# A change to a kernel

A Trainium2 kernel in raw Bass. Each change is traced through the code before it is run; then its result is given, and at the end why.

## The inputs

The reference program's inputs, by name, type and shape:

~~~text
L0_attn_hidden_states: float32 [4, 256, 512]
L0_attn_Wqkv: float32 [512, 544]
L0_attn_Wo: float32 [512, 512]
L0_ffn_router_w: float32 [512, 16]
L0_ffn_router_b: float32 [16]
L0_ffn_router_bias: float32 [16]
L0_ffn_ew1: float32 [16, 512, 128]
L0_ffn_eb1: float32 [16, 128]
L0_ffn_ew2: float32 [16, 512, 128]
L0_ffn_eb2: float32 [16, 128]
L0_ffn_ew3: float32 [16, 128, 512]
L0_ffn_eb3: float32 [16, 512]
L0_ffn_sw1: float32 [512, 256]
L0_ffn_sb1: float32 [256]
L0_ffn_sw2: float32 [512, 256]
L0_ffn_sb2: float32 [256]
L0_ffn_sw3: float32 [256, 512]
L0_ffn_sb3: float32 [512]
~~~

## The kernel

This version passes the check below. Parts that the changes do not touch are left out, as marked.

~~~python
from contextlib import ExitStack
import numpy as np
import concourse.bass as bass
from concourse import mybir
from concourse.alu_op_type import AluOpType as ALU
F32 = mybir.dt.float32
BF16 = mybir.dt.bfloat16
I32 = mybir.dt.int32
U32 = mybir.dt.uint32
ACT = mybir.ActivationFunctionType
AX_X = mybir.AxisListType.X
ds = bass.ds
P = 128
BATCH, SEQ, DIM = 4, 256, 512
TOKENS = BATCH * SEQ
NT = TOKENS // P
KC = DIM // P
E, GROUPS, INTER = 16, 4, 128
SHARED = 256
CHOICES = 2
JOBS = CHOICES * TOKENS // P + E - 1
JOBS_LEAST = CHOICES * TOKENS // P
ROWS_Y = CHOICES * TOKENS
EG = 4
FIRST = 6
AHEAD = 2
LEAD = 5
LAST = LEAD
BIASED = 3
DVE_TURNED = (5, 7)
EARLY = 2
JP = 32
HEADS, HD = 32, 16
QT = SEQ // P
NEG = -1e30
EPS = 1e-5
QPART = (0, 0, 0, 1, 1, 2)
KPART = (0, 1, 2, 0, 1, 0)
STEP = 16
STEPS = P // STEP - 1
SPREAD = len(QPART)
R_REST = SPREAD * HD
R_MAX = R_REST + 6 + QT * STEPS
ROWS = R_MAX + 3
# ... lines 45 to 50 stand in the diff
    parts, rest = [], a.astype(np.float64)
    for _ in range(3):
        bits = rest.astype(np.float32).view(np.uint32)
        bits = (bits + 0x7FFF + ((bits >> 16) & 1)) & np.uint32(0xFFFF0000)
        part = bits.astype(np.uint32).view(np.float32)
        parts.append(part)
        rest = rest - part
    return np.stack(parts)
def shape_constants():
    i = np.arange(P)
    const_f = np.zeros((P, C_END), np.float32)
    const_f[:, C_ID:C_ID + P] = np.eye(P)
    const_f[:, C_IOTA:C_IOTA + P] = i[None, :]
    const_f[:, C_PIDX] = i
    const_f[:, C_ROW:C_ROW + CHOICES * NT] = (np.arange(CHOICES * NT) * P - ROWS_Y)[None, :]
    part = np.concatenate([np.repeat(EPART, E), EPART])
    for n in range(2):
        const_f[0:GROWS, C_PART + n] = part > n
    const_b = np.zeros((P, B_END), np.float32)
    const_b[:, B_UP:B_UP + P] = i[:, None] < i[None, :]
    const_b[:, B_ONE:B_ONE + P] = 1.0
    const_b[:, B_ID:B_ID + P] = np.eye(P)
    const_b[:, B_MASK:B_MASK + P] = np.where(i[None, :] <= i[:, None], 0.0, NEG)
    for c in range(4):
        const_b[:, B_SEL + c * P:B_SEL + (c + 1) * P] = i[:, None] == (i // 32 * 32 + 2 * c + i % 2)[None, :]
    slopes = (2.0 ** (-2.0 ** (-(np.log2(HEADS) - 3)))) ** np.arange(1, HEADS + 1, dtype=np.float64)
    slopes = slopes.astype(np.float32).astype(np.float64)
    pos = np.arange(SEQ, dtype=np.float64)
    rows_q = np.concatenate([
        np.broadcast_to(bf16_parts(slopes)[:, :, None], (3, HEADS, SEQ)),
        bf16_parts(-slopes[:, None] * pos[None, :])])
    at = np.arange(SEQ)
    steps = [(t, n) for t in range(QT) for n in range(1, STEPS + 1)]
    step_q = np.stack([np.where((at // P == t) & (at % P // STEP < n), NEG, 0.0) for t, n in steps])
    step_k = np.stack([(at // P == t) & (at % P // STEP == n) for t, n in steps])
    rows_q = np.concatenate([rows_q, np.broadcast_to(step_q[:, None, :], (len(steps), HEADS, SEQ))]).astype(np.float32)
    rows_k = np.concatenate([np.tile(pos, (3, 1)), np.ones((3, SEQ)), step_k, np.ones((3, SEQ))])
    rows_k = np.repeat(rows_k[:, None, :], BATCH, 1).astype(np.float32)
    return {"const_f": const_f, "const_b": const_b, "rows_q": np.ascontiguousarray(rows_q), "rows_k": rows_k}
def build(nc, x_in, wqkv_in, wo_in, rw_in, rb_in, rbias_in, ew1, eb1, ew2, eb2, ew3, eb3,
          sw1, sb1, sw2, sb2, sw3, sb3, const_f, const_b, rows_q, rows_k, out):
    with ExitStack() as ctx:
# ... lines 93 to 95 left out
        def sem(name):
            if name not in sems:
                sems[name] = ctx.enter_context(nc.semaphore(name))
            return sems[name]
# ... lines 100 to 115 left out
        cf = sb("cf", [P, C_END])
# ... lines 117 to 126 left out
        hv = sb("hv", [P, NT, CHOICES])
# ... lines 128 to 130 left out
        ident = cf[:, C_ID:C_ID + P]
        iota = cf[:, C_IOTA:C_IOTA + P]
# ... lines 133 to 139 left out
        def view(kind, shape, dt=F32, at=None):
            n = int(np.prod(shape[1:]))
            words = n if dt != BF16 else (n + 1) // 2
            if at is None:
                at = used[kind]
                used[kind] += words
                assert used[kind] <= WORDS, (kind, used[kind])
            v = arena[0:shape[0], at:at + words]
            if dt != F32:
                v = v.bitcast(dt)
            if len(shape) == 2:
                return v
            names = "abcd"[:len(shape) - 1]
            return v.rearrange(f"p ({' '.join(names)}) -> p {' '.join(names)}",
                               **{c: s for c, s in zip(names, shape[1:])})
        xn = view("ffn", [P, NT, DIM])
        yg = view("ffn", [P, NT, CHOICES, DIM], at=0)
        xnT = view("ffn", [P, NT, KC, P])
        sg = view("ffn", [P, 2, SHARED])
        hh = view("ffn", [P, 2, SHARED])
        hT = view("ffn", [P, 2, SHARED])
        gateT = view("ffn", [GROWS, NT, P], BF16)
        hidden = (hT, hh)
        hj = view("ffn", [P, 2, P])
        early = used["ffn"]
        rowu = view("ffn", [P, JP], U32)
        rowl = view("ffn", [P, LAST], U32)
        listu = view("ffn", [P, JP], U32)
        xg_at = used["ffn"]
        xg = view("ffn", [P, 2, DIM])
        xgT = view("ffn", [P, 2, KC, P])
        onehot_p = view("ffn", [P, CHOICES * NT, P], BF16, at=xg_at)
        onehot_j = view("ffn", [P, CHOICES * NT, 2, JP], BF16, at=xg_at + CHOICES * NT * P // 2)
        jcmp = view("ffn", [E, JP, E], at=xg_at + CHOICES * NT * P // 2 + CHOICES * NT * JP)
        ysb = view("ffn", [P, 3, DIM])
        lgT = view("ffn", [P, 2 * P])
        lg = view("ffn", [P, NT, E])
        sc = view("ffn", [P, NT, E])
        t16 = view("ffn", [P, NT, E])
        red = view("ffn", [P, NT])
        gm8 = view("ffn", [P, NT, 8])
        gtop = view("ffn", [P, NT, 8])
# ... lines 182 to 188 stand in the diff
        taken = view("ffn", [P, NT, E], BF16)
# ... lines 190 to 201 stand in the diff
        ebj = view("ffn", [P, 2, JP])
        jex = view("ffn", [1, JP], I32)
        jm = view("ffn", [1, 1], I32)
        later = view("ffn", [1, E // EG - 1])
        need = view("ffn", [1, E // EG - 1], I32)
        qside = view("att", [P, 2, HEADS, SEQ], BF16)
        kT = view("att", [P, BATCH, SEQ], BF16)
        kp_at = used["att"]
        kp = view("att", [HD, 3, SEQ], BF16)
        odd = view("att", [P, SEQ])
        m3 = view("att", [P, HEADS, 3])
        nm = view("att", [P, QT, HEADS])
        mr = view("att", [QT * HEADS, P])
        mp = view("att", [QT * HEADS, 3, P], BF16)
        vv = view("att", [P, BATCH, QT, 2 * HD + 2])
        sums = (view("att", [P, SEQ], at=kp_at), view("att", [P, SEQ], at=used["att"]))
        kvT = view("att", [2 * HD, SEQ])
        used["att"] = max(used["att"], early)
        aT = [view("att", [P, KC, SEQ]) for _ in range(2)]
        xa = [a.rearrange("p c t -> p (c t)").rearrange("p (t d) -> p t d", t=QT) for a in aT[::-1]]
        xaT0 = view("att", [P, KC, SEQ])
        rest_of = xaT0[:, 0]
        inverse = xaT0[:, 1:3].rearrange("p c t -> p (c t)")[:, 0:3 * SEQ // 2].bitcast(BF16).rearrange("p (k t) -> p k t", k=3)
        pr_at = used["att"]
        pr = view("att", [P, 2, 2, 3 * 2 * P])
        xaT = (xaT0, view("att", [P, KC, SEQ], at=pr_at))
        rb = view("att", [P, 2, SEQ], at=pr_at + KC * SEQ)
        qp = view("att", [P, 3, KC, SEQ], BF16, at=pr_at + 2 * 3 * 2 * P)
        def pr_blocks(par, pair):
            return pr[:, par, pair, :].rearrange("p (n h q) -> p n h q", n=3, h=2)
        ps = ctx.enter_context(nc.psum_tensor("ps", [P, 8, 512], F32))
        PS_GU, PS_HT, PS_Y, PS_XT, PS_MISC = 0, 2, 3, 5, 7
        ps_logit = ps[:, PS_MISC, 0:256].rearrange("p (c j e) -> p j c e", c=2, j=NT // 2)[:, :, :, 0:E]
        ps_rank = ps[:, PS_MISC, 256:384].rearrange("p (t e) -> p t e", e=E)
        ps_count = ps[:, PS_MISC, 384:384 + E]
        ps_list = ps[:, PS_MISC, 416:416 + 2 * JP]
        PS_ST, PS_S, PS_O, PS_A = 0, 4, 6, 7
        def z_bank(t):
            return PS_HT if t == 7 else PS_Y + t % 2
        def bc(ap, shape):
            return ap.to_broadcast(shape)
# ... lines 243 to 267 left out
        def ffn_sp(f):
# ... lines 269 to 282 left out
            nc.sync.wait_ge(sem("jex"), f + 1)
            rest = nc.sync.value_load(jm[:], min_val=JOBS_LEAST // 2 - AHEAD, max_val=JOBS // 2 - AHEAD)
# ... lines 285 to 288 left out
            def y_rows(tiles):
                for t in tiles:
                    nc.sync.dma_start(yg[:, t], y_dram.rearrange("(c n) d -> n c d", c=CHOICES)[t * P:(t + 1) * P]).then_inc(sem(f"yg{t}"), 16)
# ... lines 292 to 302 left out
        def att_sp():
            sp = nc.sync
            def outs(b, items=range(len(ITEMS))):
                for n in items:
                    c = ITEMS[n]
                    sp.wait_ge(sem("parts"), len(ITEMS) * b + n + 1)
                    if c is None:
# ... lines 310 to 405 left out
                sp.dma_start(out[t * P:(t + 1) * P, :], x[:, t, :]).then_inc(sem("stored"), 16)
            sp.wait_ge(sem("stored"), 16 * NT)
        def bias_parts():
            pool = nc.gpsimd
            pool.wait_ge(sem("e3_in"), 16 * (len(EPART) + 1))
            pool.wait_ge(sem("cf_in"), 16)
            done = [0]
            def link(ins):
                done[0] += 1
                ins.then_inc(sem("e3"), 1)
                pool.wait_ge(sem("e3"), done[0])
            for n in range(2):
                link(pool.tensor_copy(e3x[:], e3f))
                link(pool.tensor_scalar(e3t, e3x[:], cf[0:GROWS, C_PART + n:C_PART + n + 1], None, ALU.mult))
                link(pool.tensor_tensor(e3f, e3f, e3t, ALU.subtract))
            link(pool.tensor_copy(e3x[:], e3f))
        def gate_parts(f):
            pool = nc.gpsimd
            done = [4 * f]
            def link(ins):
                done[0] += 1
                ins.then_inc(sem("gparts"), 1)
                pool.wait_ge(sem("gparts"), done[0])
            def part(n, count=1):
                return gparts[:, :, n * E:(n + count) * E].rearrange("p t (n e) -> p t n e", e=E)
            pool.wait_ge(sem("gate"), f + 1)
            for n in range(len(GPART)):
                pool.memset(gparts[:, :, len(GPART) * E + n], 1.0 if GPART[n] == 0 else 0.0)
            link(pool.tensor_copy(part(0, 3), bc(gate[:, :, None, :], [P, NT, 3, E])))
            link(pool.tensor_tensor(grest[:], gate[:], part(0)[:, :, 0, :], ALU.subtract))
            link(pool.tensor_copy(part(3, 2), bc(grest[:, :, None, :], [P, NT, 2, E])))
            link(pool.tensor_tensor(part(5)[:, :, 0, :], grest[:], part(3)[:, :, 0, :], ALU.subtract))
        def ln_rstd(f, n):
            nc.gpsimd.wait_ge(sem("var"), 2 * f + n + 1)
            at = slice(LN[f][n][0], LN[f][n][-1] + 1)
            nc.gpsimd.tensor_tensor(rstd[:, at], varE[:, at], neghalf[:, at], ALU.pow).then_inc(sem("rstd"), 1)
        def ffn_pool(f):
            pool = nc.gpsimd
            if f == 0:
                ln_rstd(0, 0)
# ... lines 446 to 453 stand in the diff
                if j >= 4:
                    pool.wait_ge(sem(f"xgt{f}"), j - 3 if j < 6 else j - 1)
                place, n = (xg_first[:, j - 2, :], j) if j in (2, 3) else (xg[:, j % 2, :], j % 2)
                pool.indirect_dma_start(place, None, xn_dram,
                                        bass.IndirectOffsetOnAxis(ap=listu[:, j:j + 1], axis=0)).then_inc(sem(f"xg{f}_{n}"), 16)
            def scatter(rows, buf, done):
                pool.indirect_dma_start(y_dram, bass.IndirectOffsetOnAxis(ap=rows, axis=0), ysb[:, buf, :], None,
                                        bounds_check=ROWS_Y - 1, oob_is_err=False).then_inc(sem(done), 16)
            def scatter_known(j):
# ... lines 463 to 468 stand in the diff
                scatter_known(j - LEAD)
            for i in range(JOBS_LEAST // 2 + 1, JOBS // 2 + 1):
                with pool.If_lt(pool.to_reg(i - 1 - AHEAD), pool.to_reg(rest)):
                    for j in (2 * i - 1, 2 * i):
                        gather(j)
                        scatter_known(j - LEAD)
            last = [pool.to_reg(2 * rest + k + 1) for k in range(LAST)]
            for k, done in enumerate(last):
                pool.wait_ge(sem("rowl"), f + 1)
                pool.wait_ge(sem(f"y_sb{f}"), done)
                par = k % 2
                if k == LAST - 1:
                    scatter(rowl[:, k:k + 1], 2, "y_end")
                else:
                    scatter(rowl[:, k:k + 1], par, f"y_out{f}_{par}")
        def att_rstd(b):
            nc.gpsimd.wait_ge(sem("a_var"), b + 1)
            nc.gpsimd.tensor_tensor(rstd[:, 2 * b:2 * b + 2], varE[:, 2 * b:2 * b + 2], neghalf[:, 0:2], ALU.pow).then_inc(sem("a_rstd"), 1)
        def att_pool():
            pool = nc.gpsimd
            def parts(b, n):
                c, i = ITEMS[n], len(ITEMS) * b + n
                r, low = (rb[:, i % 2], qp[:, :, c, :]) if c is not None else (rb[0:HD, i % 2], kp)
                pool.wait_ge(sem("rest"), i + 1)
                pool.tensor_copy(low[:, 1, :], r).then_inc(sem("part"), 1)
                pool.wait_ge(sem("part"), i + 1)
                pool.tensor_tensor(low[:, 2, :], r, low[:, 1, :], ALU.subtract).then_inc(sem("parts"), 1)
            att_rstd(0)
            att_rstd(1)
            pool.wait_ge(sem("comb"), NT // 2)
            pool.dma_start(qside[R_REST:R_MAX, 0], rows_q).then_inc(sem("rows_in"), 16)
            pool.dma_start(kT[R_REST:ROWS], rows_k).then_inc(sem("rows_in"), 16)
            for n in range(4):
                parts(0, n)
            att_rstd(2)
            parts(0, 4)
            for n in range(2):
                parts(1, n)
            att_rstd(3)
            parts(1, 2)
# ... lines 509 to 530 left out
            pool.memset(rw[:], 0.0).then_inc(sem("pool_set"), 1)
            pool.dma_start(cb[:], const_b).then_inc(sem("cb_in"), 16)
            pool.memset(neghalf[:], -0.5).then_inc(sem("pool_set"), 1)
            for g in range(1, E // EG):
                pool.memset(mark[:, g:g + 1], 0.0).then_inc(sem(f"ew_in{g}"), 1)
            pool.wait_ge(sem("pool_set"), 2)
            ffn_pool(0)
            att_pool()
            ffn_pool(1)
        def xn_bank(f, t):
            return (PS_XT if f == 0 else PS_S) + t % 2
        def xnT_copy(f, t):
            nc.scalar.wait_ge(sem("xt"), NT * f + t + 1)
            if f == 0 and t > DVE_TURNED[0]:
                nc.scalar.wait_ge(sem("xnT"), t)
            nc.scalar.copy(xnT[:, t].rearrange("p c q -> p (c q)"), ps[:, xn_bank(f, t), :]).then_inc(sem("xnT"), 1)
        def ffn_act(f):
            act = nc.scalar
            def shared_silu(t):
                act.wait_ge(sem("s_gu"), NT * f + t + 1)
                if f == 0 and t == 0:
                    act.wait_ge(sem("shb_in"), 32)
                act.activation(sg[:, t % 2, :], ps[:, PS_GU + t % 2, 0:SHARED], ACT.Silu, bias=shb[:, 0, t % 2:t % 2 + 1]).then_inc(sem("s_silu"), 1)
            if f == 1:
                shared_silu(0)
            for t in range(NT) if f == 0 else LN[1][-1]:
                if f == 1 or t not in DVE_TURNED:
                    xnT_copy(f, t)
            if f == 1:
                shared_silu(1)
            act.wait_ge(sem("lt"), f + 1)
            act.copy(lgT[:], ps[:, PS_XT, 0:2 * P]).then_inc(sem("lgT"), 1)
            act.wait_ge(sem("lg"), f + 1)
            act.activation(t16[:].rearrange("p t e -> p (t e)"), lg[:].rearrange("p t e -> p (t e)"), ACT.Exp).then_inc(sem("rexp"), 1)
            def shared(first, last):
                for t in range(first, last):
                    if t == 4 + f:
                        for n in range(2):
                            act.wait_ge(sem("gt"), 2 * f + n + 1)
                            act.copy(gateT[:, 4 * n:4 * n + 4, :].rearrange("e t q -> e (t q)"), ps[0:GROWS, PS_XT + n, :]).then_inc(sem("gateT"), 1)
                    if not (f == 1 and t < EARLY):
# ... lines 572 to 585 stand in the diff
                    act.wait_ge(sem(f"ew_in{g}"), counts[g - 1])
            def gather_copy(j, par):
                act.wait_ge(sem(f"xgt{f}"), j + 1)
                act.copy(xgT[:, par].rearrange("p c q -> p (c q)"), ps[:, PS_XT + par, :]).then_inc(sem(f"xgT{f}"), 1)
            def silu(j, par):
                act.wait_ge(sem(f"gu{f}"), j + 1)
                act.activation(sg[:, par, 0:INTER], ps[:, PS_GU + par, 0:P], ACT.Silu, bias=ebj[:, 0, ds(j, 1)]).then_inc(sem(f"silu{f}"), 1)
            def weights_copy(j, par, e):
                if not (type(j) is int and j < 2):
                    act.wait_ge(sem(f"gu{f}"), j - 1)
                act.copy(wj[:, par].rearrange("p c f -> p (c f)"), w12[:, ds(e, 1)].rearrange("p a c f -> p (a c f)")).then_inc(sem(f"wj{f}"), 1)
            weights_copy(0, 0, first[0])
            weights_copy(1, 1, first[1])
            act.wait_ge(sem("job_bias"), f + 1)
            act.copy(ebj[:].rearrange("p n j -> p (n j)"), ps[:, PS_HT, 0:2 * JP]).then_inc(sem("ebj"), 1)
            gather_copy(0, 0)
            gather_copy(1, 1)
            act.wait_ge(sem("ebj"), f + 1)
            silu(0, 0)
            gather_copy(2, 0)
            weights_copy(2, 0, first[2])
            def two_jobs(i):
                e3 = expert(2 * i + 3)
                silu(2 * i + 1, 1)
                gather_copy(2 * i + 3, 1)
                weights_copy(2 * i + 3, 1, e3)
                e4 = expert(2 * i + 4)
                silu(2 * i + 2, 0)
                gather_copy(2 * i + 4, 0)
                weights_copy(2 * i + 4, 0, e4)
            if f == 0:
                two_jobs(0)
                for g in range(1, E // EG):
                    act.wait_ge(sem(f"ew_in{g}"), 49)
            with act.Fori(1 - f, rest + 1) as i:
                two_jobs(i)
            silu(2 * rest + 3, 1)
            silu(2 * rest + 4, 0)
            shared(FIRST, NT)
        def att_act():
            act = nc.scalar
# ... lines 627 to 634 left out
            def item(b, n):
                c = ITEMS[n]
                if c is None:
# ... lines 638 to 696 left out
        def _(act):
            act.dma_start(cf[:], const_f).then_inc(sem("cf_in"), 16)
# ... lines 699 to 715 left out
        def ln_stats(f, n):
# ... lines 717 to 727 left out
            dve.tensor_scalar(varE[:, at], mv[:, at, 1], EPS, None, ALU.add).then_inc(sem("var"), 1)
        def ln_rows(f, t):
            dve = nc.vector
            dve.wait_ge(sem("rstd"), 2 * f + 1 + [t in tiles for tiles in LN[f]].index(True))
            dve.tensor_scalar(xn[:, t, :], x[:, t, :], mv[:, t, 0:1], rstd[:, t:t + 1],
                              ALU.subtract, ALU.mult).then_inc(sem("xn"), 1)
        def ffn_dve(f):
            dve = nc.vector
            count = [0]
            chain = sem(f"chain{f}")
            def link(ins):
                count[0] += 1
                ins.then_inc(chain, 1)
                dve.wait_ge(chain, count[0])
            def shared_h(t):
                dve.wait_ge(sem("s_silu"), NT * f + t + 1)
                if f == 0 and t == 0:
                    dve.wait_ge(sem("shb_in"), 32)
                if t >= 4:
                    dve.wait_ge(sem("s_z"), NT * f + 2 * (t // 2) - 2)
                dve.scalar_tensor_tensor(out=hidden[t // 2 % 2][:, t % 2, :], in0=ps[:, PS_GU + t % 2, SHARED:],
                                         scalar=shb[:, 1, t % 2:t % 2 + 1], in1=sg[:, t % 2, :],
                                         op0=ALU.add, op1=ALU.mult).then_inc(sem("s_h"), 1)
            if f == 0:
                ln_sums((0, 1))
                ln_sums((2, 3))
                ln_stats(0, 0)
                ln_sums((4, 5))
                ln_rows(0, 0)
                ln_rows(0, 1)
                ln_sums((6, 7))
                ln_stats(0, 1)
                for t in range(2, NT):
                    ln_rows(0, t)
                for t in DVE_TURNED:
                    dve.wait_ge(sem("xt"), t + 1)
                    dve.wait_ge(sem("xnT"), t)
                    dve.tensor_copy(xnT[:, t].rearrange("p c q -> p (c q)"), ps[:, xn_bank(0, t), :]).then_inc(sem("xnT"), 1)
            else:
                ln_stats(1, BATCH - 1)
                for t in LN[1][-1]:
                    ln_rows(1, t)
                shared_h(0)
                shared_h(1)
            def logits():
# ... lines 773 to 778 stand in the diff
                link(dve.tensor_reduce(red[:], lg[:], AX_X, ALU.max))
                dve.tensor_tensor(lg[:], lg[:], bc(red[:, :, None], [P, NT, E]), ALU.subtract).then_inc(sem("lg"), 1)
            def scores():
                dve.wait_ge(sem("rexp"), f + 1)
                link(dve.tensor_reduce(red[:], t16[:], AX_X, ALU.add))
                link(dve.reciprocal(red[:], red[:]))
# ... lines 785 to 791 stand in the diff
                link(ins)
                for t in range(NT):
# ... lines 794 to 803 stand in the diff
                                       sc[:].rearrange("p t (g j) -> p t g j", g=GROUPS),
                                       bc(keep[:, :, :, None], [P, NT, GROUPS, E // GROUPS]), ALU.add))
            def experts():
                for t in range(NT):
                    ins = dve.max(etop[:, t, :], t16[:, t, :])
                link(ins)
# ... lines 810 to 820 stand in the diff
                link(dve.tensor_tensor(lg[:], oh[:, 0], bc(etop[:, :, 0:1], [P, NT, E]), ALU.mult))
                dve.tensor_tensor(gate[:], lg[:], t16[:], ALU.add).then_inc(sem("gate"), 1)
            def weights_needed():
                link(dve.tensor_tensor(later[:], iota[0:1, EG:E:EG], bc(jexf[0:1, 4:5], [1, E // EG - 1]), ALU.is_le))
                dve.tensor_scalar(need[:], later[:], 48.0, 1.0, ALU.mult, ALU.add).then_inc(sem("need"), 1)
            def slots(between):
                dve.wait_ge(sem("rank"), f + 1)
# ... lines 828 to 868 stand in the diff
                link(dve.scalar_tensor_tensor(out=rowu[:], in0=ps_list[:, JP:], scalar=float(ROWS_Y), in1=listf[:], op0=ALU.add, op1=ALU.add))
                dve.tensor_scalar(listu[:], rowu[:], TOKENS - 1, None, ALU.bitwise_and).then_inc(sem("list"), 1)
            def jobs_of_experts():
                dve.tensor_scalar(of_job[:], jexf[:], cf[0:E, C_PIDX:C_PIDX + 1], None, ALU.is_equal).then_inc(sem("of_job"), 1)
            def shared_x(t):
                dve.wait_ge(sem("s_z"), NT * f + t + 1)
                dve.scalar_tensor_tensor(out=x[:, t, :], in0=ps[:, z_bank(t), :], scalar=0.5, in1=x[:, t, :],
                                         op0=ALU.mult, op1=ALU.add).then_inc(sem("s_x"), 1)
            def pairs_x(t):
                dve.wait_ge(sem(f"yg{t}"), 16 * (f + 1))
                if t < BIASED:
                    dve.wait_ge(sem("biased"), BIASED * f + t + 1)
                else:
                    dve.wait_ge(sem("s_x"), NT * f + t + 1)
                link(dve.scalar_tensor_tensor(out=x[:, t, :], in0=yg[:, t, 0, :], scalar=hv[:, t, 0:1], in1=x[:, t, :],
                                              op0=ALU.mult, op1=ALU.add))
                dve.scalar_tensor_tensor(out=x[:, t, :], in0=yg[:, t, 1, :], scalar=hv[:, t, 1:2], in1=x[:, t, :],
                                         op0=ALU.mult, op1=ALU.add).then_inc(sem("comb"), 1)
            def biases_x(t):
                dve.wait_ge(sem("c"), BIASED * f + t + 1)
                dve.wait_ge(sem("s_x"), NT * f + t + 1)
                dve.scalar_tensor_tensor(out=x[:, t, :], in0=ps[:, PS_XT + t % 2, :], scalar=0.5, in1=x[:, t, :],
                                         op0=ALU.mult, op1=ALU.add).then_inc(sem("biased"), 1)
            logits()
            scores()
            groups(lambda: None if f == 1 else shared_h(0))
            if f == 0:
                shared_h(1)
            experts()
            shared_h(2)
            if f == 1:
                shared_h(3)
            gates()
# ... lines 902 to 912 stand in the diff
                shared_h(5)
            shared_x(3)
            biases_x(0)
            biases_x(1)
            biases_x(2)
            shared_x(4)
            def gated(j, par):
                dve.wait_ge(sem(f"silu{f}"), j + 1)
                dve.scalar_tensor_tensor(out=hj[:, par, :], in0=ps[:, PS_GU + par, P:2 * P], scalar=ebj[:, 1, ds(j, 1)], in1=sg[:, par, 0:P],
                                         op0=ALU.add, op1=ALU.mult).then_inc(sem(f"h{f}"), 1)
            def rows_out(j, par, first=False):
                dve.wait_ge(sem(f"y{f}"), j + 1)
                if not first:
                    dve.wait_ge(sem(f"y_out{f}_{par}"), first_stores(j, par))
                dve.tensor_copy(ysb[:, par, :], ps[:, PS_Y + par, :]).then_inc(sem(f"y_sb{f}"), 1)
            def last_rows_out(j, par):
                dve.wait_ge(sem(f"y{f}"), j + 1)
                dve.tensor_copy(ysb[:, 2, :], ps[:, PS_Y + par, :]).then_inc(sem(f"y_sb{f}"), 1)
            def first_stores(j, par):
                return 8 * (j - par)
            dve.wait_ge(sem("jex"), f + 1)
            rest = dve.value_load(jm[:], min_val=JOBS_LEAST // 2 - AHEAD, max_val=JOBS // 2 - AHEAD)
            dve.tensor_copy(rowl[:], rowu[:, ds(2 * rest, LAST)]).then_inc(sem("rowl"), 1)
            dve.wait_ge(sem("ebj"), f + 1)
            gated(0, 0)
            gated(1, 1)
            rows_out(0, 0, first=True)
            gated(2, 0)
            rows_out(1, 1, first=True)
            gated(3, 1)
            rows_out(2, 0)
            with dve.Fori(0, rest) as i:
                gated(2 * i + 4, 0)
                rows_out(2 * i + 3, 1)
                gated(2 * i + 5, 1)
                rows_out(2 * i + 4, 0)
            gated(2 * rest + 4, 0)
            rows_out(2 * rest + 3, 1)
            last_rows_out(2 * rest + 4, 0)
            shared_x(5)
            shared_h(6)
# ... lines 954 to 970 left out
        def att_stats(b):
# ... lines 972 to 977 left out
            dve.tensor_scalar(varE[:, 2 * b:2 * b + 2], mv[:, 2 * b:2 * b + 2, 1], EPS, None, ALU.add).then_inc(sem("a_var"), 1)
        def att_norm(b):
# ... lines 980 to 983 left out
            for q in range(QT):
                t = QT * b + q
                dve.tensor_scalar(xa[b % 2][:, q, :], x[:, t, :], mv[:, t, 0:1], rstd[:, t:t + 1],
                                  ALU.subtract, ALU.mult).then_inc(sem("a_xn"), 1)
        def att_dve(pairs_x, shared_h, shared_x):
            dve = nc.vector
            link = link_a
            def rest(b, n):
# ... lines 992 to 994 left out
                if c is None:
                    dve.wait_ge(sem("kvT"), b + 1)
                    dve.scalar_tensor_tensor(out=rb[0:HD, i % 2], in0=kvT[0:HD, :], scalar=HD ** -0.5, in1=kp[:, 0, :],
                                             op0=ALU.mult, op1=ALU.subtract).then_inc(sem("rest"), 1)
                else:
                    dve.wait_ge(sem("q1"), KC * b + c + 1)
                    dve.tensor_tensor(rb[:, i % 2], ps[:, PS_ST + c, 0:SEQ], qp[:, 0, c, :], ALU.subtract).then_inc(sem("rest"), 1)
# ... lines 1002 to 1004 left out
            def maxima(b, h, bank):
                dve.wait_ge(sem("s_done"), HEADS * b + h + 1)
                dve.tensor_reduce(m3[:, h:h + 1, :], ps[:, bank, 0:3 * P].rearrange("p (n k) -> p n k", n=3),
                                  AX_X, ALU.max).then_inc(sem("s_max"), 1)
            def maxima_signed(b, half):
# ... lines 1010 to 1012 left out
                dve.tensor_scalar(nm[:, 0, hs], m3[:, hs, 0], -1.0, None, ALU.mult)
                dve.tensor_scalar(nm[:, 1, hs], m3[:, hs, 1], -1.0, None, ALU.mult).then_inc(sem("m_nm"), 1)
            def maxima_parts(b, half):
# ... lines 1016 to 1021 left out
                link(dve.tensor_tensor(mr[:], src, mp[:, 0, :], ALU.subtract))
                link(dve.tensor_copy(mp[:, 1, :], mr[:]))
                dve.tensor_tensor(mp[:, 2, :], mr[:], mp[:, 1, :], ALU.subtract).then_inc(sem("m_parts"), 1)
# ... lines 1025 to 1037 left out
            def split_high(b):
                link(dve.tensor_copy(inverse[:, 0], sums[b % 2]))
                link(dve.tensor_tensor(rest_of, sums[b % 2], inverse[:, 0], ALU.subtract))
            def split_low():
                link(dve.tensor_copy(inverse[:, 1], rest_of))
                dve.tensor_tensor(inverse[:, 2], rest_of, inverse[:, 1], ALU.subtract).then_inc(sem("inverse"), 1)
            def split(b):
                link(dve.tensor_copy(inverse[:, 0], sums[b % 2]))
                link(dve.tensor_tensor(rest_of, sums[b % 2], inverse[:, 0], ALU.subtract))
                link(dve.tensor_copy(inverse[:, 1], rest_of))
                dve.tensor_tensor(inverse[:, 2], rest_of, inverse[:, 1], ALU.subtract).then_inc(sem("inverse"), 1)
            def normalise(b, half):
                dve.wait_ge(sem("inverted"), 2 * b + half + 1)
                two = aT[b % 2][:, 2 * half:2 * half + 2].rearrange("p c t -> p (c t)")
                dve.tensor_tensor(two, ps[:, PS_A, :], two, ALU.mult).then_inc(sem("normed"), 1)
            def normalise_last(c):
# ... lines 1054 to 1059 left out
                dve.tensor_tensor(aT[b % 2][:, c, :], aT[b % 2][:, c, :], s, ALU.mult).then_inc(sem("normed"), 1)
            def residual(b, t):
                dve.wait_ge(sem("a_wo"), QT * b + t + 1)
                at = QT * b + t
                dve.tensor_tensor(x[:, at, :], ps[:, at_bank(b, t), :], x[:, at, :], ALU.add).then_inc(sem("att_x"), 1)
# ... lines 1065 to 1205 left out
        def ffn_pe(f):
# ... lines 1207 to 1244 left out
            def ranks():
                pe.wait_ge(sem("taken"), f + 1)
                pe.matmul(ps_rank, upper, taken[:], start=True, stop=True)
                for t in range(NT - 1):
                    n = NT - 1 - t
                    pe.matmul(ps_rank[:, t + 1:, :], ones, bc(taken[:, t:t + 1, :], [P, n, E]), start=False, stop=True,
# ... lines 1251 to 1254 left out
            def listing():
                pe.wait_ge(sem("onehot"), f + 1)
                n = CHOICES * NT
                for k in range(n):
                    ins = pe.matmul(ps_list, onehot_p[:, k, :], onehot_j[:, k].rearrange("p a j -> p (a j)"),
# ... lines 1260 to 1274 left out
            def job_biases():
# ... lines 1276 to 1278 left out
                for n in range(2):
                    ins = pe.matmul(ps[:, PS_HT, n * JP:(n + 1) * JP], eb[:, n * INTER:(n + 1) * INTER], of_job[:], start=True, stop=True)
                ins.then_inc(sem("job_bias"), 1)
            for t in range(FIRST):
# ... lines 1283 to 1298 left out
            pe.wait_ge(sem("jex"), f + 1)
            rest = pe.value_load(jm[:], min_val=JOBS_LEAST // 2 - AHEAD, max_val=JOBS // 2 - AHEAD)
            biases((2,))
            job_biases()
            def turn(j, par, n):
                first = type(j) is int and j in (2, 3)
# ... lines 1305 to 1309 left out
            def expert(j):
                return pe.value_load(jex[0:1, ds(j, 1)], min_val=0, max_val=E - 1)
            def up(j, par, before=None):
                pe.wait_ge(sem(f"xgT{f}"), j + 1)
                pe.wait_ge(sem(f"wj{f}"), j + 1)
                if before is not None:
# ... lines 1316 to 1321 left out
            def down(j, par, e, before=None):
                pe.wait_ge(sem(f"h{f}"), j + 1)
                if before is not None:
# ... lines 1325 to 1329 left out
            pe.wait_ge(sem("s_h"), NT * f + FIRST)
# ... lines 1331 to 1333 left out
            pe.wait_ge(sem("s_x"), NT * f + FIRST - 1)
# ... lines 1335 to 1361 left out
        def att_pe(shared_down):
# ... lines 1363 to 1377 left out
                        pe.wait_ge(sem("rest"), len(ITEMS) * (b - 1) + ITEMS.index(c) + 1)
# ... lines 1379 to 1389 left out
            def v_turn(b):
                pe.wait_ge(sem("kvT"), b + 1)
                for q in range(QT):
                    ins = pe.transpose(ps[:, PS_A, SEQ + q * 2 * HD:SEQ + (q + 1) * 2 * HD], kvT[:, q * P:(q + 1) * P], cf[0:2 * HD, C_ID:C_ID + 2 * HD])
# ... lines 1394 to 1459 left out
            for b in range(BATCH):
                for n, c in enumerate(ITEMS):
                    product = (lambda chunks: kv_product(b, chunks)) if c is None else (lambda chunks: q_product(b, c, chunks))
# ... lines 1463 to 1481 left out
            pe.wait_ge(sem("rest"), len(ITEMS) * BATCH)
# ... lines 1483 to 1585 left out
~~~

## The check

Each version is built for the chip and then run in the instruction-level simulator with its race detector on. The run must end, and the outputs must be finite and agree with the reference within bounds. A version can fail by a data race, a semaphore race, a deadlock, NaN or inf, wrong values, a read of memory that it has not written, or a refusal by the build. The simulator fills memory that was never written with NaN and refuses most reads of bytes that still belong to an earlier tile. The race detector takes semaphore waits and drains, with what follows from them, as order. Queue order serves between TensorE's matmuls and transposes, except in the row-tile case below; on another engine it does not order a compute instruction's write after an earlier compute instruction's read, whatever the distance. It also counts as data races, when nothing orders them, two engines on one PSUM bank and 32-partition quadrant, reads included; two matmuls from different row tiles of one tiling mode into one bank and quadrant; and two Pool instructions in which different Q7 cores both read or both write the same 16 partitions, the cores being counted from each operand's start partition. A wait on an engine's compute instruction covers its earlier compute instructions. Most reads of SBUF or PSUM bytes last written under another tensor's name are refused, padding included.

## Change 1, to the kernel above

~~~diff
--- before.py
+++ after.py
@@ -45,6 +45,7 @@
 GPART = (0, 0, 0, 1, 1, 2)
 EPART = (0, 1, 2, 0, 1, 0)
 GROWS = len(GPART) * (E + 1)
+ENDS = 2
 C_ID, C_IOTA, C_PIDX, C_ROW, C_PART, C_END = 0, 128, 256, 257, 273, 275
 B_UP, B_ONE, B_ID, B_MASK, B_SEL, B_END = 0, 128, 256, 384, 512, 1024
 def bf16_parts(a):
@@ -182,7 +183,6 @@
         gidx = view("ffn", [P, NT, 8], U32)
         etop = view("ffn", [P, NT, 8])
         eidx = view("ffn", [P, NT, 8], U32)
-        idxf = view("ffn", [P, NT, 2])
         keep = view("ffn", [P, NT, GROUPS])
         keep2 = view("ffn", [P, NT, GROUPS])
         oh = view("ffn", [P, CHOICES, NT, E])
@@ -190,12 +190,10 @@
         gate = view("ffn", [P, NT, E])
         grest = view("ffn", [P, NT, E])
         gparts = view("ffn", [P, NT, GROWS], BF16)
-        cnt = view("ffn", [P, 4, E])
+        cnt = view("ffn", [P, 4, 2 * E])
         cnti = view("ffn", [P, E], I32)
-        slot = view("ffn", [P, CHOICES, NT])
         sloti = view("ffn", [P, CHOICES, NT], I32)
         sji = view("ffn", [P, 2, CHOICES * NT], I32)
-        sjf = view("ffn", [P, 2, CHOICES * NT])
         listf = view("ffn", [P, JP])
         jexf = view("ffn", [E, JP])
         of_job = view("ffn", [E, JP])
@@ -446,8 +444,6 @@
                 ln_rstd(0, 1)
                 bias_parts()
             gate_parts(f)
-            pool.wait_ge(sem("jex"), f + 1)
-            rest = pool.value_load(jm[:], min_val=JOBS_LEAST // 2 - AHEAD, max_val=JOBS // 2 - AHEAD)
             pool.wait_ge(sem("xn_out"), 16 * NT * f + 16 * NT)
             pool.wait_ge(sem("list"), f + 1)
             def gather(j):
@@ -463,6 +459,9 @@
                 pool.wait_ge(sem(f"y_sb{f}"), j + 1)
                 scatter(rowu[:, j:j + 1], j % 2, f"y_out{f}_{j % 2}")
             for j in range(LEAD):
+                if j == 4:
+                    pool.wait_ge(sem("jex"), f + 1)
+                    rest = pool.value_load(jm[:], min_val=JOBS_LEAST // 2 - AHEAD, max_val=JOBS // 2 - AHEAD)
                 gather(j)
             for j in range(LEAD, JOBS_LEAST + 1):
                 gather(j)
@@ -572,14 +571,13 @@
                         shared_silu(t)
             def expert(j):
                 return act.value_load(jex[0:1, ds(j, 1)], min_val=0, max_val=E - 1)
-            shared(0, FIRST - 1)
+            shared(0, FIRST)
             act.wait_ge(sem("jex"), f + 1)
             rest = act.value_load(jm[:], min_val=JOBS_LEAST // 2 - AHEAD, max_val=JOBS // 2 - AHEAD)
             first = [expert(j) for j in range(3)]
             if f == 0:
                 act.wait_ge(sem("need"), 1)
                 counts = [act.value_load(need[0:1, g - 1:g], min_val=1, max_val=49) for g in range(1, E // EG)]
-            shared(FIRST - 1, FIRST)
             if f == 0:
                 act.wait_ge(sem("ew_in0"), 48)
                 for g in range(1, E // EG):
@@ -773,6 +771,8 @@
                 if f == 0:
                     dve.wait_ge(sem("cf_in"), 16)
                     dve.wait_ge(sem("small_in"), 48)
+                dve.memset(gm8[:], -3e38)
+                link(dve.memset(cnt[:, 0:3, 0:E], 0.0))
                 dve.wait_ge(sem("logit"), f + 1)
                 link(dve.tensor_tensor(lg[:].rearrange("p (j c) e -> p j c e", c=2), ps_logit,
                                        bc(rbc[:, 0:1, None, :], [P, NT // 2, 2, E]), ALU.add))
@@ -785,7 +785,6 @@
                 link(dve.tensor_tensor(t16[:], t16[:], bc(red[:, :, None], [P, NT, E]), ALU.mult))
                 link(dve.tensor_tensor(sc[:], t16[:], bc(rbc[:, 1:2, :], [P, NT, E]), ALU.add))
             def groups(between):
-                link(dve.memset(gm8[:], -3e38))
                 link(dve.tensor_reduce(gm8[:, :, 0:GROUPS], sc[:].rearrange("p t (g j) -> p t g j", g=GROUPS), AX_X, ALU.max))
                 for t in range(NT):
                     ins = dve.max(gtop[:, t, :], gm8[:, t, :])
@@ -794,10 +793,9 @@
                     ins = dve.max_index(gidx[:, t, :], gtop[:, t, :], gm8[:, t, :])
                 link(ins)
                 between()
-                link(dve.tensor_copy(idxf[:], gidx[:, :, 0:2]))
                 iota4 = bc(iota[:, None, 0:GROUPS], [P, NT, GROUPS])
-                dve.tensor_tensor(keep[:], iota4, bc(idxf[:, :, 0:1], [P, NT, GROUPS]), ALU.is_equal)
-                link(dve.tensor_tensor(keep2[:], iota4, bc(idxf[:, :, 1:2], [P, NT, GROUPS]), ALU.is_equal))
+                dve.tensor_tensor(keep[:], iota4, bc(gidx[:, :, 0:1], [P, NT, GROUPS]), ALU.is_equal)
+                link(dve.tensor_tensor(keep2[:], iota4, bc(gidx[:, :, 1:2], [P, NT, GROUPS]), ALU.is_equal))
                 link(dve.tensor_tensor(keep[:], keep[:], keep2[:], ALU.add))
                 link(dve.tensor_scalar(keep[:], keep[:], -NEG, NEG, ALU.mult, ALU.add))
                 link(dve.tensor_tensor(t16[:].rearrange("p t (g j) -> p t g j", g=GROUPS),
@@ -810,11 +808,10 @@
                 for t in range(NT):
                     ins = dve.max_index(eidx[:, t, :], etop[:, t, :], t16[:, t, :])
                 link(ins)
-                link(dve.tensor_copy(idxf[:], eidx[:, :, 0:2]))
                 dve.tensor_scalar(hv[:], etop[:, :, 0:CHOICES], 0.5, None, ALU.mult)
                 iota16 = bc(iota[:, None, 0:E], [P, NT, E])
-                dve.tensor_tensor(oh[:, 0], iota16, bc(idxf[:, :, 0:1], [P, NT, E]), ALU.is_equal)
-                link(dve.tensor_tensor(oh[:, 1], iota16, bc(idxf[:, :, 1:2], [P, NT, E]), ALU.is_equal))
+                dve.tensor_tensor(oh[:, 0], iota16, bc(eidx[:, :, 0:1], [P, NT, E]), ALU.is_equal)
+                link(dve.tensor_tensor(oh[:, 1], iota16, bc(eidx[:, :, 1:2], [P, NT, E]), ALU.is_equal))
                 dve.tensor_tensor(taken[:], oh[:, 0], oh[:, 1], ALU.add).then_inc(sem("taken"), 1)
             def gates():
                 dve.tensor_tensor(t16[:], oh[:, 1], bc(etop[:, :, 1:2], [P, NT, E]), ALU.mult)
@@ -828,41 +825,40 @@
                 if f == 0:
                     dve.wait_ge(sem("e3"), 7)
                 link(dve.tensor_scalar(cnti[:], ps_count, float(P - 1), None, ALU.add))
-                link(dve.tensor_scalar(cnti[:], cnti[:], P.bit_length() - 1, None, ALU.arith_shift_right))
-                link(dve.tensor_copy(cnt[:, 0, :], cnti[:]))
-                link(dve.tensor_copy(cnt[:, 1, :], cnti[:]))
-                a, b, s = 1, 2, 1
+                link(dve.tensor_scalar(cnti[:], cnti[:], -P, None, ALU.bitwise_and))
+                link(dve.tensor_copy(cnt[:, 0, E:], cnti[:]))
+                a, b, s = 0, 1, 1
                 while s < E:
-                    dve.tensor_copy(cnt[:, b, 0:s], cnt[:, a, 0:s])
-                    link(dve.tensor_tensor(cnt[:, b, s:], cnt[:, a, s:], cnt[:, a, 0:E - s], ALU.add))
-                    a, b, s = b, a, 2 * s
-                end = cnt[0:1, a, :]
-                link(dve.tensor_scalar(jm[:], end[:, E - 1:E], float(2 * AHEAD), None, ALU.subtract))
+                    link(dve.tensor_tensor(cnt[:, b, E:], cnt[:, a, E:], cnt[:, a, E - s:2 * E - s], ALU.add))
+                    a, b, s = b, 3 - b, 2 * s
+                assert a == ENDS
+                link(dve.tensor_tensor(cnt[:, 3, 0:E], cnt[:, ENDS, E:], cnt[:, 0, E:], ALU.subtract))
+                link(dve.tensor_tensor(t16[:], ps_rank, bc(cnt[:, 3:4, 0:E], [P, NT, E]), ALU.add))
+                for c in range(CHOICES):
+                    ins = dve.tensor_tensor(oh[:, c], oh[:, c], t16[:], ALU.mult)
+                link(ins)
+                link(dve.tensor_reduce(sloti[:].rearrange("p c t -> p (c t)"), oh[:].rearrange("p c t e -> p (c t) e"), AX_X, ALU.add))
+                si = sloti[:].rearrange("p c t -> p (c t)")
+                dve.tensor_scalar(sji[:, 0, :], si, P.bit_length() - 1, None, ALU.arith_shift_right)
+                link(dve.tensor_scalar(sji[:, 1, :], si, P - 1, None, ALU.bitwise_and))
+                between()
+                n = CHOICES * NT
+                dve.tensor_tensor(onehot_p[:], bc(iota[:, None, :], [P, n, P]), bc(sji[:, 1, :, None], [P, n, P]), ALU.is_equal)
+                link(dve.tensor_tensor(onehot_j[:, :, 1, :], bc(iota[:, None, 0:JP], [P, n, JP]), bc(sji[:, 0, :, None], [P, n, JP]), ALU.is_equal))
+                link(dve.tensor_scalar(onehot_j[:, :, 0, :], onehot_j[:, :, 1, :], cf[:, C_PIDX:C_PIDX + 1], None, ALU.mult))
+                dve.tensor_tensor(onehot_j[:, :, 1, :], onehot_j[:, :, 1, :], bc(cf[:, C_ROW:C_ROW + n, None], [P, n, JP]),
+                                  ALU.mult).then_inc(sem("onehot"), 1)
+            def jobs():
+                jobs_end = cnt[:, 3, E:]
+                link(dve.tensor_scalar(jobs_end, cnt[:, ENDS, E:], 1.0 / P, None, ALU.mult))
+                link(dve.tensor_tensor(jcmp[:], bc(cnt[0:E, 3, None, E:], [E, JP, E]), bc(iota[0:E, 0:JP, None], [E, JP, E]), ALU.is_le))
+                link(dve.tensor_scalar(jm[:], jobs_end[0:1, E - 1:E], float(2 * AHEAD), None, ALU.subtract))
                 link(dve.tensor_scalar(jm[:], jm[:], 1, None, ALU.arith_shift_right))
-                link(dve.tensor_tensor(jcmp[:], bc(cnt[0:E, a, None, :], [E, JP, E]), bc(iota[0:E, 0:JP, None], [E, JP, E]), ALU.is_le))
+            def experts_of_jobs():
                 link(dve.tensor_reduce(jexf[:], jcmp[:], AX_X, ALU.add))
                 dve.tensor_scalar(jex[:], jexf[0:1, :], float(E - 1), None, ALU.min).then_inc(sem("jex"), 1)
                 if f == 0:
                     weights_needed()
-                link(dve.tensor_tensor(cnt[:, 3, :], cnt[:, a, :], cnt[:, 0, :], ALU.subtract))
-                link(dve.tensor_scalar(cnt[:, 3, :], cnt[:, 3, :], float(P), None, ALU.mult))
-                link(dve.tensor_tensor(t16[:], ps_rank, bc(cnt[:, 3:4, :], [P, NT, E]), ALU.add))
-                for c in range(CHOICES):
-                    ins = dve.tensor_tensor(oh[:, c], oh[:, c], t16[:], ALU.mult)
-                link(ins)
-                link(dve.tensor_reduce(slot[:].rearrange("p c t -> p (c t)"), oh[:].rearrange("p c t e -> p (c t) e"), AX_X, ALU.add))
-                link(dve.tensor_copy(sloti[:], slot[:]))
-                si = sloti[:].rearrange("p c t -> p (c t)")
-                dve.tensor_scalar(sji[:, 0, :], si, P.bit_length() - 1, None, ALU.arith_shift_right)
-                link(dve.tensor_scalar(sji[:, 1, :], si, P - 1, None, ALU.bitwise_and))
-                link(dve.tensor_copy(sjf[:], sji[:]))
-                between()
-                n = CHOICES * NT
-                dve.tensor_tensor(onehot_p[:], bc(iota[:, None, :], [P, n, P]), bc(sjf[:, 1, :, None], [P, n, P]), ALU.is_equal)
-                link(dve.tensor_tensor(onehot_j[:, :, 1, :], bc(iota[:, None, 0:JP], [P, n, JP]), bc(sjf[:, 0, :, None], [P, n, JP]), ALU.is_equal))
-                link(dve.tensor_scalar(onehot_j[:, :, 0, :], onehot_j[:, :, 1, :], cf[:, C_PIDX:C_PIDX + 1], None, ALU.mult))
-                dve.tensor_tensor(onehot_j[:, :, 1, :], onehot_j[:, :, 1, :], bc(cf[:, C_ROW:C_ROW + n, None], [P, n, JP]),
-                                  ALU.mult).then_inc(sem("onehot"), 1)
             def token_list():
                 dve.wait_ge(sem("listed"), f + 1)
                 link(dve.tensor_copy(listf[:], ps_list[:, 0:JP]))
@@ -902,11 +898,14 @@
             shared_x(0)
             if f == 0:
                 slots(lambda: (shared_h(3), shared_x(1)))
+                jobs()
                 shared_h(4)
             else:
                 slots(lambda: (shared_h(4), shared_x(1), shared_x(2)))
+                jobs()
                 shared_h(5)
             token_list()
+            experts_of_jobs()
             jobs_of_experts()
             if f == 0:
                 shared_x(2)
~~~

### Trace

1. Hunks in order:
   - `ENDS = 2` added.
   - `idxf`, `slot` and `sjf` removed; `cnt` widened to [P, 4, 2E].
   - Pool's `jex` wait and `rest` load move from before the gathers to just before `gather(4)`.
   - ACT issues all of `shared(0, FIRST)` before its `jex` wait.
   - The `gm8` memset moves into `logits()`, joined by a zeroing of `cnt[:, 0:3, 0:E]`.
   - `gidx` and `eidx` (U32) are compared with `iota` directly.
   - `slots` now counts in rows and reduces into I32 `sloti`. `jm`/`jcmp` move to `jobs()`, and `jexf`/`jex`/`need` to `experts_of_jobs()` after `token_list()`.

2. Space, in words per partition. `idxf` 8·2 = 16, `slot` 2·8 = 16 and `sjf` 2·16 = 32 free 64 words. `cnt` grows from 64 to 128. The net is zero. Removed names have no remaining use in the printed lines.

3. Prefix sum.
   - Counts go to `cnt[:, 0, E:]`; the zero half serves index E−s.
   - s=1 reads row 0 and writes row 1. `a, b = b, 3 - b` gives a=1, b=2.
   - s=2 writes row 2, s=4 writes row 1, s=8 writes row 2, and the loop ends with a=2, so `assert a == ENDS` holds.
   - At s=8 the shifted slice is 8:24, whose first eight words are zeros from the memset. At s=1 it is 15:31.
   - Row 0 is never overwritten, so `cnt[:, ENDS, E:] - cnt[:, 0, E:]` is the exclusive start.
   - Each step is linked, so each RAW and WAR has a wait.

4. Values. `(count + 127) & -128` rounds up to whole jobs in rows, and the old multiplication by P is rightly gone. Starts, ranks and slots stay below 2^24, so fp32 is exact. In `jobs()`, ends times 1/128 is exact. `jm` is again (jobs − 4) >> 1, and `jcmp` compares job ends with job numbers as before.

5. Are the new operand dtypes legal?
   - The Trainium skill's Vector engine page says integer operands are converted to fp32, exact below 2^24. That covers I32 and U32 inputs beside F32 `iota`.
   - `-P` as a bitwise immediate has the wanted pattern 0xFFFFFF80 in 32 bits; whether the builder packs a negative there is not visible.
   - `tensor_reduce(sloti..., ALU.add)` writes I32 from fp32 inputs. The sum has one nonzero term out of 16, so the value is exact. A builder check on add-reductions with a non-fp32 output could object. Lines 93 to 95 are left out and might relax such a check. This remains the main open refusal.

6. Do the early memsets race? `dve.memset(gm8[:])` is followed by `link(dve.memset(cnt...))`, whose wait covers both before the later reads. For f=0 no printed earlier access uses those words. For f=1 they may lie over attention views. DVE has by then waited in `residual` for `a_wo` = QT·3+2 = 8, the last output-projection product of PE. That follows the normalisations, DVE's own included. `shared_h(1)` then waits `s_silu`, which covers ACT's earlier attention work. Pool's `parts` and SP's copies feed PE's products, though some of those waits are left out. The visible chain puts the memset after attention.

7. Removed copies and their links. After `max_index` comes `link(ins)`, then the comparisons read `gidx` or `eidx`. The dropped link guarded only `idxf`. `sloti` is linked before the shift, and both `sji` writes are covered by the second's link before the one-hots.

8. `jcmp` now lives longer: is it overwritten?
   - `onehot_p` takes 1024 words from `xg_at`, `onehot_j` 512 more, and `jcmp` 1536 to 2048. `xg` covers 0 to 1024 and `xgT` 1024 to 2048.
   - So `jcmp` shares bytes with `xgT[:, 1]` but not with the gathers' `xg`, nor with `onehot_j`, which PE is reading in `listing`.
   - Pool may gather jobs 0 to 3 after `list` and before `jcmp` is reduced. Jobs 0 and 1 land in `xg`; 2 and 3 land in `xg_first`, whose definition is left out.
   - `gather_copy(1, 1)` writes the shared bytes, but ACT first passes `act.wait_ge(sem("jex"), f + 1)`. The reduction of `jcmp` is linked before the `jex` increment, so that wait closes the overlap.

9. Does `jex` after the list make a cycle?
   - PE's `job_biases` follows its `jex` wait and uses `of_job`, which DVE always wrote after `token_list`. Hence `listing` already had to precede that wait on PE.
   - For f=1, DVE does `shared_h(5)` before `token_list`, thus now before `jex`. It needs `s_silu` for tile 5. Had ACT kept tile 5 behind `jex`, there would be a cycle; `shared(0, FIRST)` removes it.
   - ACT at tile 5 needs `s_gu`, which reuses the bank after `shared_h(3)`. That runs inside `between()` for f=0 and before `gates()` for f=1.
   - For f=1, tile 5 also waits `gt`, fed by Pool's `gate_parts`, which itself needs only `gate`. PE's exact loop body is left out.

10. Does Pool progress? Gathers 0 to 3 have no job wait. At j=4 `jex` comes from DVE with no wait on another engine between `token_list` and it. `gather(4)` then waits `xgt` ≥ 1, which PE raises after its own `jex` wait. `rest` is bound at j=4, before `If_lt(... rest)`, and `jm` was written before `jex`.

11. `need` is computed from linked `jexf`, and ACT waits `need` after `jex`. `jobs_of_experts` reads the same linked `jexf`. `jobs()` touches no PSUM, so listing into bank 7 after `onehot` meets no DVE read; DVE returns to `ps_list` after `listed`.

12. No certain fault appears. The riskiest new access is the late `jcmp` read against `xgT[:, 1]`, closed by ACT's `jex` wait. The cycle risk at tile 5 is met by the moved `shared` call. A builder refusal of the I32 add-reduction or the negative immediate is the leading alternative, ahead of a hidden-line hang. A pass is the expected result.

Verdict before the run: it passes the check (chance of passing: 72 in 100).

### Result

The version was refused by the build.

~~~text
ValueError: Not accumulating in float32! This might be a precision bug. Fix or silence `with nc.allow_low_precision(reason=...):`
  line 1181, in build: @block.vector
  line 1183, in _: att_dve(*ffn_dve(0))
  line 900, in ffn_dve: slots(lambda: (shared_h(3), shared_x(1)))
  line 840, in slots: link(dve.tensor_reduce(sloti[:].rearrange("p c t -> p (c t)"), oh[:].rearrange("p c t e -> p (c t) e"), AX_X, ALU.add))
~~~

## Trying a fix

Step 5 found it: line 840, reached for `f` = 0 from line 900, add-reduces `oh` into I32 `sloti`, refused as "Not accumulating in float32". The repair tried here is an F32 sum and a linked copy; idle `listf` holds the 16 words without new space.

~~~diff
--- before.py
+++ after.py
@@ -838,6 +838,8 @@
                     ins = dve.tensor_tensor(oh[:, c], oh[:, c], t16[:], ALU.mult)
                 link(ins)
-                link(dve.tensor_reduce(sloti[:].rearrange("p c t -> p (c t)"), oh[:].rearrange("p c t e -> p (c t) e"), AX_X, ALU.add))
+                slot = listf[:, 0:CHOICES * NT]
+                link(dve.tensor_reduce(slot, oh[:].rearrange("p c t e -> p (c t) e"), AX_X, ALU.add))
                 si = sloti[:].rearrange("p c t -> p (c t)")
+                link(dve.tensor_copy(si, slot))
                 dve.tensor_scalar(sji[:, 0, :], si, P.bit_length() - 1, None, ALU.arith_shift_right)
                 link(dve.tensor_scalar(sji[:, 1, :], si, P - 1, None, ALU.bitwise_and))
~~~

The sum now lands in F32 and a linked copy makes the exact integers. `listf` is next written in `token_list()`, after the copy's link, and the space total stays the same. Building had passed the `-P` mask, but its value in the run is untested. The gathers into `xg_first`, now free to start before `jcmp` is reduced, rest on a left-out definition and could race. These risks leave a pass likely. Chance of passing: 77 in 100.

The patched version passed the check.

The run confirms that an F32 sum and a linked copy get past the build, and that `-P`, the later `jcmp` reduction and the gathers into `xg_first` raise nothing in the simulator; the patched version was not run on a chip. The fear about `xg_first` was a guess at a left-out definition. The patch cures the fault for the check and gives up only the direct sum into `sloti`.

## Why change 1 failed

The rule comes from the message: an add-reduction whose output is not float32 is refused unless it stands inside `nc.allow_low_precision(reason=...)`. Before the change the sum went to `slot`, a view with the default F32, and a separate `link(dve.tensor_copy(sloti[:], slot[:]))` converted it. The values, exact in either form, play no part in the refusal.

On a chip. The build refuses this version, so no program exists and nothing reaches a chip.

The trace in hindsight. Step 5 found the place and called it the main open refusal, but left it undecided: "Lines 93 to 95 are left out and might relax such a check." No printed line shows such a relaxation, and step 12 ranked the refusal below a pass. The diff shows the passing code reducing into F32 `slot` and copying afterwards, and the other printed add-reductions, such as those into `red` and `jexf`, have an F32 output. The I32 output was the one new form among these reductions.

Step 5's other candidate, the `-P` immediate in `bitwise_and`, stands unchanged in the patched version, which passed, so it was no refusal. Step 6 argued the order for the second call partly through waits it admitted were left out; the patched version keeps those memsets, which supports the conclusion in the simulator only.

To carry over. When a change drops a conversion copy and lets an add-reduction write an integer or narrower tile directly, check the output dtype against the builder's accumulation check and look for a printed `allow_low_precision` around it; exact values do not satisfy a check that goes by dtype.
